# Moving one query projection of each attention group out of the tail and into the first step of the group that uses it

A Trainium2 kernel in raw Bass, reviewed for correctness before it was run.

## The reference

~~~python
import numpy as np
import jax
import jax.numpy as jnp
def _softmax(x, axis=-1):
    return jax.nn.softmax(x, axis=axis)
def _gelu(x):
    return jax.nn.gelu(x, approximate=True)
def _silu(x):
    return jax.nn.silu(x)
def _sigmoid(x):
    return jax.nn.sigmoid(x)
def _layernorm(x, axis=-1, eps=1e-05):
    m = jnp.mean(x, axis=axis, keepdims=True)
    v = jnp.var(x, axis=axis, keepdims=True)
    return (x - m) / jnp.sqrt(v + eps)
def _scatter_add(tgt, idx, src, axis=0):
    return tgt.at[idx].add(src)
def _segment_sum(src, seg, n):
    return jax.ops.segment_sum(src, seg, n)
kernel_name = 'mk_sandwich_d1_jaxref_r8_ff4c01'
def setup_inputs(seed: int=0):
    np.random.seed(seed)
    _w = jnp.asarray
    def _L0_attn_setup():
        import jax, jax.numpy as jnp
        import numpy as np
        B, S, EMB = (2, 256, 512)
        NHEADS, KVHEADS, HEAD_D = (32, 8, 128)
        SPLITS = (NHEADS * HEAD_D, KVHEADS * HEAD_D, KVHEADS * HEAD_D)
        key = jax.random.key(seed)
        k1, k2, k3 = jax.random.split(key, 3)
        q = jax.random.normal(k1, (B, S, EMB), dtype=jnp.float32)
        w_qkv = jax.random.normal(k2, (sum(SPLITS), EMB), dtype=jnp.float32) * 0.02
        w_dense = jax.random.normal(k3, (EMB, NHEADS * HEAD_D), dtype=jnp.float32) * 0.02
        return {'q': q, 'w_qkv': w_qkv, 'w_dense': w_dense}
    _L0_attn_in = _L0_attn_setup()
    def _L0_ffn_setup():
        import jax, jax.numpy as jnp
        import numpy as np
        BS = 128
        FP8_MAX = 448.0
        def act_quant(x):
            T, K = x.shape
            xb = x.reshape(T, K // BS, BS)
            amax = jnp.max(jnp.abs(xb), axis=-1)
            scale = amax / FP8_MAX + 1e-12
            xq = (xb / scale[:, :, None]).reshape(T, K)
            return (xq, scale)
        def linear_dsv3(x, wq, w_scale):
            T, K = x.shape
            N = wq.shape[0]
            xq, xs = act_quant(x)
            xdq = (xq.reshape(T, K // BS, BS) * xs[:, :, None]).reshape(T, K)
            wdq = (wq.reshape(N // BS, BS, K // BS, BS) * w_scale[:, None, :, None]).reshape(N, K)
            return xdq @ wdq.T
        key = jax.random.key(seed)
        ks = jax.random.split(key, 4)
        DIM, INTER = (512, 1792)
        def make_qweight(k, n, m):
            w = jax.random.normal(k, (n, m), dtype=jnp.float32) * 0.02
            wb = w.reshape(n // BS, BS, m // BS, BS)
            amax = jnp.max(jnp.abs(wb), axis=(1, 3))
            scale = amax / FP8_MAX + 1e-12
            wq = (wb / scale[:, None, :, None]).reshape(n, m)
            return (wq, scale)
        x = jax.random.normal(ks[0], (2, 128, DIM), dtype=jnp.float32)
        w1, w1_scale = make_qweight(ks[1], INTER, DIM)
        w3, w3_scale = make_qweight(ks[2], INTER, DIM)
        w2, w2_scale = make_qweight(ks[3], DIM, INTER)
        return {'x': x, 'w1': w1, 'w1_scale': w1_scale, 'w3': w3, 'w3_scale': w3_scale, 'w2': w2, 'w2_scale': w2_scale}
    _L0_ffn_in = _L0_ffn_setup()
    _d = {'L0_attn_q': _L0_attn_in['q'], 'L0_attn_w_qkv': _L0_attn_in['w_qkv'], 'L0_attn_w_dense': _L0_attn_in['w_dense'], 'L0_ffn_w1': _L0_ffn_in['w1'], 'L0_ffn_w1_scale': _L0_ffn_in['w1_scale'], 'L0_ffn_w3': _L0_ffn_in['w3'], 'L0_ffn_w3_scale': _L0_ffn_in['w3_scale'], 'L0_ffn_w2': _L0_ffn_in['w2'], 'L0_ffn_w2_scale': _L0_ffn_in['w2_scale']}
    _x0 = _d['L0_attn_q']
    _d['L0_attn_q'] = jax.random.normal(jax.random.fold_in(jax.random.key(seed), 1), (1, 1024, 512), dtype=_x0.dtype)
    del _x0
    return _d
def reference(L0_attn_q, L0_attn_w_qkv, L0_attn_w_dense, L0_ffn_w1, L0_ffn_w1_scale, L0_ffn_w3, L0_ffn_w3_scale, L0_ffn_w2, L0_ffn_w2_scale):
    def _L0_attn_ref(q, w_qkv, w_dense):
        import jax, jax.numpy as jnp
        import numpy as np
        B, S, EMB = (2, 256, 512)
        NHEADS, KVHEADS, HEAD_D = (32, 8, 128)
        SPLITS = (NHEADS * HEAD_D, KVHEADS * HEAD_D, KVHEADS * HEAD_D)
        Bq, Sq, _ = q.shape
        qkv = q @ w_qkv.T
        qs, ks, vs = jnp.split(qkv, np.cumsum(SPLITS)[:-1], axis=-1)
        G = NHEADS // KVHEADS
        qh = qs.reshape(Bq, Sq, KVHEADS, G, HEAD_D)
        kh = ks.reshape(Bq, Sq, KVHEADS, HEAD_D)
        vh = vs.reshape(Bq, Sq, KVHEADS, HEAD_D)
        scale = 1.0 / jnp.sqrt(jnp.float32(HEAD_D))
        scores = jnp.einsum('bskgd,btkd->bkgst', qh, kh) * scale
        causal = jnp.tril(jnp.ones((Sq, Sq), dtype=bool))
        scores = jnp.where(causal, scores, jnp.finfo(scores.dtype).min)
        probs = jax.nn.softmax(scores, axis=-1)
        attn = jnp.einsum('bkgst,btkd->bskgd', probs, vh)
        attn = attn.reshape(Bq, Sq, NHEADS * HEAD_D)
        return attn @ w_dense.T
    def _L0_ffn_ref(x, w1, w1_scale, w3, w3_scale, w2, w2_scale):
        import jax, jax.numpy as jnp
        import numpy as np
        BS = 128
        FP8_MAX = 448.0
        def act_quant(x):
            T, K = x.shape
            xb = x.reshape(T, K // BS, BS)
            amax = jnp.max(jnp.abs(xb), axis=-1)
            scale = amax / FP8_MAX + 1e-12
            xq = (xb / scale[:, :, None]).reshape(T, K)
            return (xq, scale)
        def linear_dsv3(x, wq, w_scale):
            T, K = x.shape
            N = wq.shape[0]
            xq, xs = act_quant(x)
            xdq = (xq.reshape(T, K // BS, BS) * xs[:, :, None]).reshape(T, K)
            wdq = (wq.reshape(N // BS, BS, K // BS, BS) * w_scale[:, None, :, None]).reshape(N, K)
            return xdq @ wdq.T
        B, S, D = x.shape
        xf = x.reshape(-1, D)
        g = linear_dsv3(xf, w1, w1_scale)
        u = linear_dsv3(xf, w3, w3_scale)
        h = jax.nn.silu(g) * u
        y = linear_dsv3(h, w2, w2_scale)
        return y.reshape(B, S, D)
    x = L0_attn_q
    x = x + _layernorm(_L0_attn_ref(_layernorm(x, axis=-1), L0_attn_w_qkv, L0_attn_w_dense), axis=-1)
    x = x + _layernorm(_L0_ffn_ref(_layernorm(x, axis=-1), L0_ffn_w1, L0_ffn_w1_scale, L0_ffn_w3, L0_ffn_w3_scale, L0_ffn_w2, L0_ffn_w2_scale), axis=-1)
    return x
_drawn_inputs = setup_inputs
def setup_inputs(seed=0):
    import zlib
    import numpy as np
    out = dict(_drawn_inputs(seed))
    spreads = {}
    factors = {}
    for name, (base, spread) in spreads.items():
        noise = np.random.default_rng([zlib.crc32(name.encode()), seed]).standard_normal(out[name].shape)
        drawn = base * np.exp(spread * noise) if base else spread * noise
        out[name] = jnp.asarray(drawn.astype(out[name].dtype))
    for name, factor in factors.items():
        out[name] = (out[name] * factor).astype(out[name].dtype)
    return out
~~~

## The kernel before

This version passed the check below.

Parts that the change does not touch are left out, as marked.

~~~python
from contextlib import ExitStack
import concourse.bass as bass
from concourse import mybir
F32 = mybir.dt.float32
F32R = mybir.dt.float32r
ALU = mybir.AluOpType
ACT = mybir.ActivationFunctionType
AXX = mybir.AxisListType.X
P = 128
BANK = 512
NEG = -1.0e38
EPS = 1e-5
FP8_MAX = 448.0
SCALE_FLOOR = 1e-12
def sandwich_kernel(nc, x, w_attn, w_dense, w_up, w_down, s_up, s_down, out):
    S, D = x.shape
    G = w_attn.shape[0]
    KT = D // P
    WC = w_attn.shape[3]
    HG = WC // P - 2
    NT = S // P
    NH = S // BANK
    C = w_up.shape[0]
    CW = w_up.shape[3] // 2
    CB = CW // P
    SCALE = float(P) ** -0.5
    K_COL, V_COL = HG * P, (HG + 1) * P
    TPB = BANK // P
    assert D == BANK and HG == TPB and HG * P == D and C % 2 == 1 and 2 * CW == BANK and NH == 2
    ORDER = [t for a in range(NT // 2) for t in (a, NT - 1 - a)]
    def p_banks(s):
        return (ORDER[s] + TPB) // TPB
    NORMS = [[("center_y", 2), ("scales", 4)], [("norm_y", 2)], [("center_x1", 3), ("residual", 2)],
             [("norm_x1", 3), ("stat_x1", 2)]]
    def step_items(s, last):
        items, following, two = [], s < NT - 1, p_banks(s) == 2
        shares = [[], [0], [1], []] if two and following else [[], [0, 1], [], [2]] if two else [[], [0], [1], [2, 3]]
        exps = [("E", s, HG - 1)] if s == 1 else []
        exps += [("E", s + 1, h) for h in range(HG - 1 if s == 0 else HG) if following]
        for h in range(HG):
            items.append(("P", s, 0, h))
            if following:
                items.append(("S", s + 1, h))
            elif h == 0 and not last:
                items.append(("K", 0))
            if s == 1 or h >= 1:
                items += exps[:1]
                del exps[:1]
            if s >= 1:
                items += [("Y", s - 1, head) for head in shares[h]]
            if last:
                items += [(kind, s - lag) for kind, lag in NORMS[h] if s >= lag]
        if two:
            if following:
                items += [("P", s, 1, 0), *exps, ("Y", s - 1, 2), ("P", s, 1, 1), ("Y", s - 1, 3),
                          ("P", s, 1, 2), ("PV", s, 0), ("P", s, 1, 3), ("PV", s, 1)]
            else:
                items += [("P", s, 1, 0), ("Y", s - 1, 3), ("P", s, 1, 1), *([] if last else [("Q", 0, 0)]),
                          ("P", s, 1, 2), ("PV", s, 0), ("PV", s, 1), ("P", s, 1, 3)]
        items += exps if not two else []
        if s >= 1:
            items.append(("A", s - 1))
        if last:
            if 1 <= s <= KT or s >= NT - CB:
                items.append(("W", s - 1 if s <= KT else KT + s - (NT - CB)))
            items += [(kind, s - lag) for kind, lag in (("stat_y", 1), ("root_y", 1), ("root_x1", 2), ("quantise", 4))
                      if s >= lag]
        items += [("PV", s, j) for j in range(2 if two else 0, ORDER[s] + 1)]
        items.append(("O", s))
        if not last and 1 <= s <= KT:
            items.append(("W", s - 1))
        return items
    def ending(share):
        return [("K", 1), ("S", 0, 0), ("VT", 1), ("S", 0, 1), ("Q", 1, 0), ("V", 1), ("S", 0, 2), ("S", 0, 3), *share,
                ("E", 0, 0), ("E", 0, 1), ("Q", 1, 1), ("E", 0, 2), ("E", 0, 3), ("Q", 1, 2), ("Q", 1, 3)]
    PROLOGUE = [*(("X", i) for i in range(TPB)), ("K", 0), ("X", 4), ("VT", 0), ("X", 5), ("Q", 0, 0), ("X", 6),
                ("V", 0), ("X", 7), ("Q", 0, 1), ("Q", 0, 2), ("Q", 0, 3)] + ending([])
    GROUP = ([item for s in range(NT) for item in step_items(s, False)]
             + [("VT", 0), *(("Y", NT - 1, h) for h in range(HG - 1)), ("V", 0), ("Q", 0, 1), ("Q", 0, 2), ("Q", 0, 3)]
             + ending([("Y", NT - 1, HG - 1)]) + [("A", NT - 1), ("D",)])
    LAST_GROUP = [item for s in range(NT) for item in step_items(s, True)]
    def turns(items):
        return [item for item in items if item[0] in ("X", "K", "Q", "VT", "V", "P")]
    def copies(items):
        return [item for item in turns(items) if item[0] != "VT"]
    class Part:
        def __init__(self, items, g, uses, hi_copies):
            self.items, self.g, self.uses, self.hi_copies = items, g, uses, hi_copies
            self.first = items is PROLOGUE
            self.turn = {item: k for k, item in enumerate(turns(items))}
            self.copy = {item: k for k, item in enumerate(copies(items))}
            ring = [item for item in turns(items) if item[0] != "X"]
            self.bank = {item: k % 2 for k, item in enumerate(ring)}
        def place(self, item):
            if item[0] == "X":
                return psS[:, item[1] % 4 // 2, item[1] % 2 * BANK:(item[1] % 2 + 1) * BANK]
            return psT[:, self.bank[item], :]
        def before(self, item):
            same = [k for other, k in self.turn.items() if k < self.turn[item]
                    and (other[0] == item[0] == "X" and other[1] % 4 == item[1] % 4
                         or "X" not in (other[0], item[0]) and self.bank[other] == self.bank[item])]
            return max(same) + 1 if same else 0
        def use(self, item):
            return self.uses + self.turn[item]
        def hi(self, item):
            return self.hi_copies + self.copy[item] + 1
    T_PRO, T_GROUP = len(turns(PROLOGUE)), len(turns(GROUP))
    H_PRO, H_GROUP = len(copies(PROLOGUE)), len(copies(GROUP))
    T_LAST = T_PRO + (G - 1) * T_GROUP
    T_ATT = T_LAST + len(turns(LAST_GROUP))
    H_ATT = H_PRO + (G - 1) * H_GROUP + len(copies(LAST_GROUP))
    assert (T_PRO - NT) % 2 == 0 and T_GROUP % 2 == 0 and T_ATT % 2 == 0
    def prologue():
        return Part(PROLOGUE, -1, 0, 0)
    def group(g):
        return Part(GROUP, g, T_GROUP * g + T_PRO, H_GROUP * g + H_PRO)
    def last_group():
        return Part(LAST_GROUP, G - 1, T_LAST, H_PRO + (G - 1) * H_GROUP)
    with ExitStack() as ctx:
        def sb(name, shape, dt=F32):
            return ctx.enter_context(nc.sbuf_tensor(name, shape, dt))
        def sem(name):
            return ctx.enter_context(nc.semaphore(name))
        xnT_hi = sb("xnT_hi", [P, KT, S], F32R)
        xnT_lo_at = nc.sbuf_base
        xnT = [xnT_hi, sb("xnT_lo", [P, KT, S], F32R)]
        w = [sb(f"w_{p}", [P, KT, WC], F32R) for p in ("hi", "lo")]
        qT = [sb(f"qT_{p}", [P, HG, S], F32R) for p in ("hi", "lo")]
        kT = [sb(f"kT_{p}", [P, S], F32R) for p in ("hi", "lo")]
        v = [sb(f"v_{p}", [P, NT, P], F32R) for p in ("hi", "lo")]
        wd = [sb(f"wd_{p}", [P, HG, D], F32R) for p in ("hi", "lo")]
        pT = [sb(f"pT_{p}", [P, NT, BANK], F32R) for p in ("hi", "lo")]
        oT = [sb(f"oT_{p}", [P, BANK], F32R) for p in ("hi", "lo")]
        probs = sb("probs", [P, HG, S])
        vt = sb("vt", [P, BANK])
        xt = probs[:].rearrange("p h (u d) -> p (h u) d", d=D)
        y = sb("y", [P, NT, D])
        raw = sb("raw", [P, KT * WC])
        mask = sb("mask", [P, S])
        ident = sb("ident", [P, P])
        s_up_b = sb("s_up_b", [P, s_up.shape[1]])
        s_down_b = sb("s_down_b", [P, s_down.shape[1]])
        negmax = sb("negmax", [P, HG])
        lsum = sb("lsum", [P, HG])
        rsum = sb("rsum", [P, HG])
        st = sb("st", [P, 2, 6])
        mv = sb("mv", [P, NT, 2])
        mv1 = sb("mv1", [P, NT, 2])
        rstd = sb("rstd", [P, NT])
        rstd1 = sb("rstd1", [P, NT])
        nmean = sb("nmean", [P, NT])
        nmean1 = sb("nmean1", [P, NT])
        half = sb("half", [P, 1])
        amax = sb("amax", [P, 2, KT])
        qs = sb("qs", [P, 2, KT])
        qr = sb("qr", [P, 2, KT])
        hmax = sb("hmax", [P, 2, CB])
        hs = sb("hs", [P, 2, CB])
        hr = sb("hr", [P, 2, CB])
        x1 = nc.alloc_sbuf_tensor_at("x1", [P, NT, D], F32, offset=xnT_lo_at)
        xn1T = [xnT_hi[:], pT[1][:].rearrange("p j c -> p (j c)").rearrange("p (k s) -> p k s", k=KT)]
# ... lines 162 to 167 left out
        UPC = KT * 2 * CW
        raw_up = raw[:, 0:UPC].rearrange("p (k c) -> p k c", k=KT)
        raw_down = raw[:, UPC:UPC + CB * D].rearrange("p (k d) -> p k d", k=CB)
        psS = ctx.enter_context(nc.psum_tensor("psS", [P, 2, S], F32))
        psT = ctx.enter_context(nc.psum_tensor("psT", [P, 2, BANK], F32))
        psOY = ctx.enter_context(nc.psum_tensor("psOY", [P, 2, BANK], F32))
# ... lines 174 to 198 left out
        xn1_ready = sem("xn1_ready")
        t_full = sem("t_full")
        t_hi = sem("t_hi")
        t_done = sem("t_done")
        s_full = sem("s_full")
        s_done = sem("s_done")
# ... lines 205 to 226 left out
        z_ready = sem("z_ready")
        fin_ready = sem("fin_ready")
        last_ready = sem("last_ready")
        block = ctx.enter_context(nc.Block())
        def score_offset(i):
            return P if (i + 1) * P > BANK and (i + 1) * P % BANK == P else 0
        def softmax_count(part, s, h):
            return (part.g + (1 if s == 0 else 0)) * (NT * HG) + s * HG + h + 1
        def behind(item):
            back = {len(turns(p)) - 1 - turns(p).index(item) for p in (PROLOGUE, GROUP)}
            assert len(back) == 1
            return back.pop()
        def tile_of(t, i):
            return t[:, :, i * P:(i + 1) * P]
        def free_size(ap):
            return ap.shape[1] * (ap.shape[2] if len(ap.shape) == 3 else 1)
        def turned(item):
            kind, *a = item
            if kind == "X":
                return [tile_of(t, a[0]) for t in xnT]
            if kind == "K":
                return [t[:, a[0] * BANK:(a[0] + 1) * BANK] for t in kT]
            if kind == "Q":
                return [t[:, a[1], a[0] * BANK:(a[0] + 1) * BANK] for t in qT]
            if kind == "V":
                return [t[:, a[0] * TPB:(a[0] + 1) * TPB, :] for t in v]
            s, b, h = a
            return [t[:, b * TPB:min((b + 1) * TPB, ORDER[s] + 1), h * P:(h + 1) * P] for t in pT]
        def split_passes(a, b):
            (a_hi, a_lo), (b_hi, b_lo) = a, b
            return [(a_hi, b_hi), (a_hi, b_lo), (a_lo, b_hi)]
        @block.sync
        def _(sp):
            for i in range(NT):
                sp.dma_start(xt[:, i, :], x[i * P:(i + 1) * P, :]).then_inc(x_in[i], 16)
                for k in {2: (0,), 3: (1, 2, 3)}.get(i, ()):
                    sp.dma_start(raw_w[:, k, :], w_attn[0][:, k, :]).then_inc(w0_in[k], 16)
            for table, source in ((s_up_b, s_up), (s_down_b, s_down)):
                sp.dma_start(table[:], source.broadcast_to([P, source.shape[1]])).then_inc(scales_in, 16)
            sp.wait_ge(raw_free, 1)
            sp.dma_start(raw_wd, w_dense[0]).then_inc(wd_in, 16)
            with sp.Fori(0, G - 1) as g:
                sp.wait_ge(raw_free, 2 * g + 2)
                sp.dma_start(raw_w, w_attn[g + 1]).then_inc(w_in, 16)
                sp.wait_ge(raw_free, 2 * g + 3)
                sp.dma_start(raw_wd, w_dense[g + 1]).then_inc(wd_in, 16)
            sp.wait_ge(raw_free, 2 * G)
            sp.dma_start(raw_up, w_up[0]).then_inc(ffn_in, 16)
            sp.dma_start(raw_down, w_down[0]).then_inc(ffn_in, 16)
            sp.wait_ge(t_full, T_LAST)
            for i in ORDER:
                sp.dma_start(x1[:, i, :], x[i * P:(i + 1) * P, :]).then_inc(x_in[i], 16)
            with sp.Fori(1, C) as c:
                sp.wait_ge(raw_free, 2 * G + c)
                sp.dma_start(raw_up, w_up[c]).then_inc(ffn_in, 16)
                sp.dma_start(raw_down, w_down[c]).then_inc(ffn_in, 16)
            for s, i in enumerate(ORDER):
                if s < NT - 1:
                    sp.wait_ge(fin_ready, s + 1)
                else:
                    sp.wait_ge(last_ready, 1)
                sp.dma_start(out[i * P:(i + 1) * P, :], x1[:, i, :]).then_inc(out_done, 16)
            sp.wait_ge(out_done, 16 * NT)
        @block.gpsimd
        def _(pool):
            STEP_GROUP = HG + KT
            STEP_FFN = (G - 1) * STEP_GROUP + HG
            PIECES = KT + CB
            def inverse_root(rs, means, i, stat, done):
                pool.wait_ge(stat, i + 1)
                nc.gpsimd.tensor_tensor(rs[:, i:i + 1], means[:, i, 1:2], half[:], ALU.pow).then_inc(done, 1)
            def split(parts, source, step, done):
                wait_apart()
                nc.gpsimd.tensor_scalar(parts[0], source, 1.0, 1.0, ALU.mult, ALU.mult).then_inc(pool_step, 1)
                pool.wait_ge(pool_step, step)
                nc.gpsimd.tensor_tensor(parts[1], source, parts[0].bitcast(F32), ALU.subtract).then_inc(done, 1)
            def wait_apart():
                pool.sem_inc(pool_passed, 1)
            def norm_head(part, s, h):
                pool.wait_ge(r_done, softmax_count(part, s, h))
                wait_apart()
                cols = (ORDER[s] + 1) * P
                nc.gpsimd.tensor_scalar(probs[:, h, 0:cols], probs[:, h, 0:cols], rsum[:, h:h + 1], 1.0,
                                        ALU.mult, ALU.mult).then_inc(p_ready, 1)
            def w0_lo(k):
                pool.wait_ge(w0_hi, k + 1)
                nc.gpsimd.tensor_tensor(w[1][:, k, :], raw_w[:, k, :], w[0][:, k, :].bitcast(F32),
                                        ALU.subtract).then_inc(w_ready, 1)
            def split_projections(g, k):
                split([t[:, k, :] for t in w], raw_w[:, k, :], (g - 1) * STEP_GROUP + HG + k + 1, w_ready)
                if k == KT - 1:
                    pool.wait_ge(w_ready, g * KT + KT)
                    pool.sem_inc(raw_free, 1)
            def split_dense(g):
                pool.wait_ge(wd_in, 16 * g + 16)
                for h in range(HG):
                    split([t[:, h, :] for t in wd], raw_wd[:, h, :], g * STEP_GROUP + h + 1, wd_ready)
                pool.wait_ge(wd_ready, g * HG + HG)
                pool.sem_inc(raw_free, 1)
            def prepare(c, slot, k):
                if k < KT:
                    source, parts = raw_up[:, k, :], [t[:, k, 0:2 * CW] for t in (w, qT)[slot]]
                    table, at, n, done = s_up_b, c * (KT * 2 * CB) + k * 2 * CB, 2 * CB, up_ready
                else:
                    source, parts = raw_down[:, k - KT, :], [t[:, slot * CB + k - KT, :] for t in down_w]
                    table, at, n, done = s_down_b, c * (CB * D // P) + (k - KT) * (D // P), D // P, down_ready
# ... lines 333 to 351 left out
            def feed_forward_chunk(c, slot, following):
                for i in range(NT):
                    quantise_hidden(c * NT + i, i % 2)
                    if following:
                        if i == 0:
                            pool.wait_ge(ffn_in, 32 * c + 64)
                            pool.wait_ge(gu_full, c * NT)
                        if i == KT:
                            pool.wait_ge(d_full, c * NT)
                        if i < PIECES:
                            prepare(c + 1, 1 - slot, i)
                    elif i >= 2:
                        finish(i - 2)
            def finish(s):
                if s < NT:
                    inverse_root(rstd, mv, s, stat_fin, rstd_fin)
                if s >= 1:
                    i = ORDER[s - 1]
                    pool.wait_ge(z_ready, s)
                    nc.gpsimd.tensor_tensor(x1[:, i, :], x1[:, i, :], y[:, i, :], ALU.add).then_inc(fin_ready, 1)
            nc.gpsimd.memset(half[:], -0.5).then_inc(const_ready, 1)
            nc.gpsimd.memset(ident[:], 0.0).then_inc(const_ready, 1)
            nc.gpsimd.memset(mask[:], 0.0).then_inc(const_ready, 1)
            pool.wait_ge(const_ready, 3)
            nc.gpsimd.affine_select(out=ident[:], in_=ident[:], compare_op=ALU.not_equal, fill=1.0, base=0,
                                    pattern=[[-1, P]], channel_multiplier=1).then_inc(const_ready, 1)
            nc.gpsimd.affine_select(out=mask[:, S - P:S], in_=mask[:, S - P:S], compare_op=ALU.is_ge, fill=NEG,
                                    base=0, pattern=[[-1, P]], channel_multiplier=1).then_inc(const_ready, 1)
            for i in range(NT):
                inverse_root(rstd, mv, i, stat_x, rstd_x)
                if i == TPB - 2:
                    w0_lo(0)
                if i == TPB - 1:
                    for k in range(1, KT - 1):
                        w0_lo(k)
            pool.wait_ge(w_ready, KT)
            pool.sem_inc(raw_free, 1)
            nc.gpsimd.memset(y[:], 0.0).then_inc(const_ready, 1)
            split_dense(0)
            for h in range(HG):
                norm_head(prologue(), 0, h)
            with pool.Fori(0, G - 1) as g:
                part = group(g)
                for kind, *args in part.items:
                    if kind == "E":
                        norm_head(part, *args)
                    elif kind == "W":
                        if args == [0]:
                            pool.wait_ge(w_in, 16 * g + 16)
                            pool.wait_ge(t_full, part.uses)
                        split_projections(g + 1, *args)
                    elif kind == "D":
                        pool.wait_ge(y_full, g * NT + NT)
                        split_dense(g + 1)
            def root_y(s):
                inverse_root(rstd, mv, s, stat_y, rstd_y)
            def root_x1(s):
                inverse_root(rstd1, mv1, s, stat_x1, rstd_x1)
            def quantise_tile(s):
                pool.wait_ge(scaled, s + 1)
                quantise(y[:, ORDER[s], :], qs[:, s % 2, :], qr[:, s % 2, :], xn1_ready)
            part = last_group()
            for kind, *args in part.items:
                if kind == "E":
                    norm_head(part, *args)
                elif kind == "W":
                    if args == [0]:
                        pool.wait_ge(scales_in, 32)
                        pool.wait_ge(ffn_in, 32)
                        pool.wait_ge(t_full, T_LAST)
                    if args == [KT]:
                        pool.wait_ge(s_full, G * NT * HG)
                    prepare(0, 0, *args)
                elif kind == "root_y":
                    root_y(*args)
                elif kind == "root_x1":
                    root_x1(*args)
                elif kind == "quantise":
                    quantise_tile(*args)
            root_y(NT - 1)
            quantise_tile(NT - 4)
            root_x1(NT - 2)
            for n in range(NT):
                quantise_hidden(n, n % 2)
                if n < 3:
                    quantise_tile(NT - 3 + n)
                if n == 0:
                    root_x1(NT - 1)
                if n == 1:
                    pool.wait_ge(ffn_in, 64)
                if 1 <= n <= PIECES:
                    prepare(1, 1, n - 1)
            with pool.Fori(0, (C - 3) // 2) as r:
                for e in range(2):
                    feed_forward_chunk(2 * r + 1 + e, (1 + e) % 2, True)
            feed_forward_chunk(C - 2, 1, True)
            feed_forward_chunk(C - 1, 0, False)
            for s in (NT - 2, NT - 1):
                finish(s)
        @block.scalar
        def _(act):
            def hi_of_turn(dst, bank, count):
                act.wait_ge(t_full, count)
                src = bank[:, 0:free_size(dst)]
                if len(dst.shape) == 3:
                    src = src.rearrange("p (a b) -> p a b", b=P)
                nc.scalar.copy(dst, src).then_inc(t_hi, 1)
            def exponentials(part, s, h):
                act.wait_ge(s_done, 2 + softmax_count(part, s, h))
                row = probs[:, h, 0:(ORDER[s] + 1) * P]
                nc.scalar.activation(row, row, ACT.Exp, bias=negmax[:, h:h + 1], scale=-1.0,
                                     accum_out=lsum[:, h:h + 1]).then_inc(e_done, 1)
            def center(dst, src, negmean, s, stat):
                act.wait_ge(stat, s + 1)
                nc.scalar.activation(dst, src, ACT.Identity, bias=negmean[:, s:s + 1]).then_inc(centered, 1)
            def norm(dst, rs, s, root, uses, done):
                act.wait_ge(centered, uses)
                act.wait_ge(root, s + 1)
                nc.scalar.activation(dst, dst, ACT.Copy, scale=rs[:, s:s + 1]).then_inc(done, 1)
# ... lines 471 to 480 left out
            def attention(part):
                for item in part.items:
                    kind, *args = item
                    if item in part.copy:
                        hi_of_turn(turned(item)[0], part.place(item), part.use(item) + 1)
                        if kind == "X" and args[0] < KT:
                            act.wait_ge(w0_in[args[0]], 16)
                            nc.scalar.copy(w[0][:, args[0], :], raw_w[:, args[0], :]).then_inc(w0_hi, 1)
# ... lines 489 to 502 left out
            with act.Fori(0, G - 1) as g:
                attention(group(g))
            attention(last_group())
            for n in range(NT + 1):
                if n >= 1:
                    silu_gate(n - 1, (n - 1) % 2)
                for i in ((0, 1) if n == 0 else (n + 1,)):
                    if i < NT:
                        hi_of_turn(tile_of(xn1T[0], ORDER[i]), psT[:, i % 2, :], T_ATT + i + 1)
                if n < 3:
                    for kind, s in ((("center_y", NT - 2), ("norm_y", NT - 2), ("center_x1", NT - 3), ("norm_x1", NT - 3)),
# ... lines 514 to 525 left out
        def _(dve):
# ... lines 527 to 531 left out
            def lo_part(dst, psum, hi):
                return nc.vector.tensor_tensor(dst, psum, hi.bitcast(F32), ALU.subtract)
            def lo_of_turn(parts, bank, count):
                dve.wait_ge(t_hi, count)
                src = bank[:, 0:free_size(parts[1])]
                if len(parts[1].shape) == 3:
                    src = src.rearrange("p (a b) -> p a b", b=P)
                lo_part(parts[1], src, parts[0]).then_inc(t_done, 1)
            def masked_max(part, s, h):
                dve.wait_ge(s_full, softmax_count(part, s, h))
# ... lines 542 to 551 left out
            def attention(part):
                for item in part.items:
# ... lines 554 to 560 left out
                    if kind == "VT":
                        dve.wait_ge(t_full, part.use(item) + 1)
                        nc.vector.tensor_copy(vt[:], part.place(item)).then_inc(t_done, 1)
                    elif item in part.copy:
                        lo_of_turn(turned(item), part.place(item), part.hi(item))
# ... lines 566 to 640 left out
            def lo_of_hidden(n, slot):
                dve.wait_ge(ht_hi, n + 1)
                lo_part(hT[1][:, slot, :], psS[:, slot, BANK:BANK + CW], hT[0][:, slot, :]).then_inc(ht_done, 1)
            def add_down(n, s, first):
                dve.wait_ge(d_full, n + 1)
                tile, bank = y[:, ORDER[s], :], psOY[:, s % 2, :]
                if first:
                    nc.vector.tensor_copy(tile, bank).then_inc(d_done, 1)
                else:
                    nc.vector.tensor_tensor(tile, bank, tile, ALU.add).then_inc(d_done, 1)
            dve.sem_inc(s_done, 2)
            dve.sem_inc(o_done, 1)
# ... lines 653 to 659 left out
            with dve.Fori(0, G - 1) as g:
                attention(group(g))
            attention(last_group())
            for n in range(NT + 1):
                if n >= 1:
                    make_hidden(n - 1, (n - 1) % 2)
                for i in ((0, 1) if n == 0 else (n + 1,)):
                    if i < NT:
                        lo_of_turn([tile_of(t, ORDER[i]) for t in xn1T], psT[:, i % 2, :], H_ATT + i + 1)
                    if NT - 2 <= i < NT:
                        link(nc.vector.memset(y[:, ORDER[i], :], 0.0))
                if n == 0:
                    add_projection(last_group(), NT - 1)
                    output_statistics(NT - 1)
                if n >= 2:
# ... lines 675 to 701 left out
            for m in range(2 * NT):
                feed_forward_step((C - 2) * NT + m, m)
                if m == 2 * NT - 1:
                    lo_of_hidden(C * NT - 1, 1)
                if m - 2 >= NT:
                    finish(m - 2 - NT)
            for s in (NT - 2, NT - 1):
                add_down((C - 1) * NT + s, s, False)
                finish(s)
            finish(NT)
        @block.tensor
        def _(pe):
            def product(dst, pieces, **flags):
                terms = [t for lhs, rhs in pieces for t in split_passes(lhs, rhs)]
                for k, (a, b) in enumerate(terms):
                    last = nc.tensor.matmul(dst, a, b, start=(k == 0), stop=(k == len(terms) - 1))
                return last
            def turn_bank(part, item):
                if not part.first:
                    pe.wait_ge(t_done, part.use(item) - 1)
                elif part.before(item):
                    pe.wait_ge(t_done, part.before(item))
                return part.place(item)
            def project(part, item, col, half, first=False):
                bank = turn_bank(part, item)
                for m in range(KT):
                    if first and (m == 0 or not part.first):
                        pe.wait_ge(w_ready, KT if part.first else (part.g + 1) * KT + m + 1)
                    terms = split_passes([t[:, m, col:col + P] for t in w],
                                         [t[:, m, half * BANK:(half + 1) * BANK] for t in xnT])
                    for k, (a, b) in enumerate(terms):
                        last = nc.tensor.matmul(bank, a, b, start=(m == 0 and k == 0), stop=(m == KT - 1 and k == 2))
                last.then_inc(t_full, 1)
            def turn_tile(bank, src, ready, count):
                pe.wait_ge(ready, count)
                for m in range(KT):
                    last = nc.tensor.transpose(bank[:, m * P:(m + 1) * P], src[:, m * P:(m + 1) * P], ident[:])
                last.then_inc(t_full, 1)
            def turn_values(part, item):
                bank = turn_bank(part, item)
                pe.wait_ge(t_done, part.use(("VT", item[1])) + 1)
                for m in range(TPB):
                    last = nc.tensor.transpose(bank[:, m * P:(m + 1) * P], vt[:, m * P:(m + 1) * P], ident[:])
                last.then_inc(t_full, 1)
            def scores(part, s, h):
                i = ORDER[s]
                if s == 0 and h == 0:
                    pe.wait_ge(t_done, part.use(("Q", 0, HG - 1)) + 1)
                if s == 1:
                    pe.wait_ge(t_done, part.uses - behind(("Q", 1, h)))
                pe.wait_ge(s_done, softmax_count(part, s, h))
                at, key = score_offset(i), 0
                while key < (i + 1) * P:
                    cols = max(2 * P, min(BANK - (at + key) % BANK, (i + 1) * P - key))
                    last = product(psS[:, h % 2, at + key:at + key + cols],
                                   [([t[:, h, i * P:(i + 1) * P] for t in qT], [t[:, key:key + cols] for t in kT])])
                    key += cols
                last.then_inc(s_full, 1)
            def turn_probs(part, item):
                _, s, b, h = item
                bank = turn_bank(part, item)
                if b == 0:
                    pe.wait_ge(p_ready, part.g * (NT * HG) + s * HG + h + 1)
                for j in range(b * TPB, min((b + 1) * TPB, ORDER[s] + 1)):
                    last = nc.tensor.transpose(bank[:, (j % TPB) * P:(j % TPB + 1) * P],
                                               probs[:, h, j * P:(j + 1) * P], ident[:])
                last.then_inc(t_full, 1)
            def weighted_values(part, s, j):
                if j == 0:
                    pe.wait_ge(o_done, part.g * NT + s + 1)
                if j % TPB == 0:
                    pe.wait_ge(t_done, part.use(("P", s, j // TPB, HG - 1)) + 1)
                for k, (a, b) in enumerate(split_passes([t[:, j, :] for t in v], [t[:, j, :] for t in pT])):
                    last = nc.tensor.matmul(psO, a, b, start=(j == 0 and k == 0), stop=(j == ORDER[s] and k == 2))
                if j == ORDER[s]:
                    last.then_inc(o_full, 1)
            def output_share(part, s, h):
                g = part.g
                if h == 0:
                    pe.wait_ge(o_done, g * NT + s + 2)
                    pe.wait_ge(y_done, g * NT + s + 1)
                    if s == 0:
                        pe.wait_ge(wd_ready, g * HG + HG)
                terms = split_passes([t[:, h * P:(h + 1) * P] for t in oT], [t[:, h, :] for t in wd])
                for k, (a, b) in enumerate(terms):
                    last = nc.tensor.matmul(psY, a, b, start=(h == 0 and k == 0), stop=(h == HG - 1 and k == 2))
                if h == HG - 1:
                    last.then_inc(y_full, 1)
            def attention(part):
                for item in part.items:
                    kind, *args = item
                    if kind == "X":
                        turn_tile(turn_bank(part, item), xt[:, args[0], :], xn_ready, args[0] + 1)
                    elif kind == "K":
                        if part.first:
                            pe.wait_ge(t_done, part.use(("X", (args[0] + 1) * TPB - 1)) + 1)
                        project(part, item, K_COL, args[0], first=(args[0] == 0))
                    elif kind == "VT":
                        project(part, item, V_COL, args[0])
# ... lines 801 to 835 left out
            with pe.Fori(0, G - 1) as g:
                attention(group(g))
            attention(last_group())
            for n in range(NT + 1):
                if n >= 1:
                    if n == 1:
                        pe.wait_ge(up_ready, KT)
                        pe.wait_ge(s_done, G * NT * HG + 2)
                    pe.wait_ge(t_done, T_ATT + n)
                    gate_up(n - 1, (n - 1) % 2, ORDER[n - 1], up_place[0])
                for i in ((0, 1) if n == 0 else (n + 1,)):
                    if i < NT:
                        pe.wait_ge(t_done, T_ATT + i - 1)
                        turn_tile(psT[:, i % 2, :], y[:, ORDER[i], :], xn1_ready, i + 1)
                if n == 0:
                    for h in range(HG):
                        output_share(last_group(), NT - 1, h)
                if n >= 3:
                    if n == 3:
# ... lines 855 to 859 left out
            with pe.Fori(0, (C - 1) // 2) as r:
                for m in range(2 * NT):
# ... lines 862 to 866 left out
                    if m % NT == 2:
                        pe.wait_ge(down_ready, (2 * CB) * r + (2 + m // NT) * CB)
                    down(n - 2, m % 2, parity if m % NT >= 2 else 1 - parity)
                    turn_hidden(n - 1, (m - 1) % 2)
            turn_hidden(C * NT - 1, 1)
            down(C * NT - 2, 0, (C - 1) % 2)
            down(C * NT - 1, 1, (C - 1) % 2)
def kernel(L0_attn_q, L0_attn_w_qkv, L0_attn_w_dense, L0_ffn_w1, L0_ffn_w1_scale, L0_ffn_w3, L0_ffn_w3_scale,
# ... lines 875 to 879 left out
    S, D = x.shape
    KT, G, HG, C = D // P, 8, 4, 7
# ... lines 882 to 888 left out
    F = w1.shape[0]
    CW = F // C
    CB = CW // P
# ... lines 892 to 898 left out
    for name, a in (("x", x), ("w_attn", w_attn), ("w_dense", w_dense), ("w_up", w_up), ("w_down", w_down),
                    ("s_up", s_up), ("s_down", s_down)):
        arrays[f"in_{name}"] = np.ascontiguousarray(a)
        args.append(nc.dram_tensor(f"in_{name}", a.shape, F32, kind="ExternalInput").ap())
    args.append(nc.dram_tensor("result", (S, D), F32, kind="ExternalOutput").ap())
# ... lines 904 to 907 left out
~~~

## The change

The last query projection, head 3 over the second half of the sequence, leaves the prologue and the tail of each group. It now runs in step 0 of the group that consumes it, between the score products of step 1, so the tail is shorter and the tensor engine has independent work in a latency-bound step. The two-bank transpose ring gets its parity from the prologue's length, because the prologue now has an odd number of ring uses. The waits that protect the projection weights, the low half of the normalised input and the score operand are restated in terms of the moved item.

~~~diff
--- before.py
+++ after.py
@@ -27,8 +27,9 @@
     K_COL, V_COL = HG * P, (HG + 1) * P
     TPB = BANK // P
     assert D == BANK and HG == TPB and HG * P == D and C % 2 == 1 and 2 * CW == BANK and NH == 2
     ORDER = [t for a in range(NT // 2) for t in (a, NT - 1 - a)]
+    LAST_Q = ("Q", 1, HG - 1)
     def p_banks(s):
         return (ORDER[s] + TPB) // TPB
     NORMS = [[("center_y", 2), ("scales", 4)], [("norm_y", 2)], [("center_x1", 3), ("residual", 2)],
              [("norm_x1", 3), ("stat_x1", 2)]]
@@ -40,8 +41,10 @@
         for h in range(HG):
             items.append(("P", s, 0, h))
             if following:
                 items.append(("S", s + 1, h))
+                if s == 0 and h == 1:
+                    items.append(LAST_Q)
             elif h == 0 and not last:
                 items.append(("K", 0))
             if s == 1 or h >= 1:
                 items += exps[:1]
@@ -71,9 +74,9 @@
             items.append(("W", s - 1))
         return items
     def ending(share):
         return [("K", 1), ("S", 0, 0), ("VT", 1), ("S", 0, 1), ("Q", 1, 0), ("V", 1), ("S", 0, 2), ("S", 0, 3), *share,
-                ("E", 0, 0), ("E", 0, 1), ("Q", 1, 1), ("E", 0, 2), ("E", 0, 3), ("Q", 1, 2), ("Q", 1, 3)]
+                ("E", 0, 0), ("E", 0, 1), ("Q", 1, 1), ("E", 0, 2), ("E", 0, 3), ("Q", 1, 2)]
     PROLOGUE = [*(("X", i) for i in range(TPB)), ("K", 0), ("X", 4), ("VT", 0), ("X", 5), ("Q", 0, 0), ("X", 6),
                 ("V", 0), ("X", 7), ("Q", 0, 1), ("Q", 0, 2), ("Q", 0, 3)] + ending([])
     GROUP = ([item for s in range(NT) for item in step_items(s, False)]
              + [("VT", 0), *(("Y", NT - 1, h) for h in range(HG - 1)), ("V", 0), ("Q", 0, 1), ("Q", 0, 2), ("Q", 0, 3)]
@@ -89,9 +92,9 @@
             self.first = items is PROLOGUE
             self.turn = {item: k for k, item in enumerate(turns(items))}
             self.copy = {item: k for k, item in enumerate(copies(items))}
             ring = [item for item in turns(items) if item[0] != "X"]
-            self.bank = {item: k % 2 for k, item in enumerate(ring)}
+            self.bank = {item: (k if self.first else RING_PRO + k) % 2 for k, item in enumerate(ring)}
         def place(self, item):
             if item[0] == "X":
                 return psS[:, item[1] % 4 // 2, item[1] % 2 * BANK:(item[1] % 2 + 1) * BANK]
             return psT[:, self.bank[item], :]
@@ -104,13 +107,14 @@
             return self.uses + self.turn[item]
         def hi(self, item):
             return self.hi_copies + self.copy[item] + 1
     T_PRO, T_GROUP = len(turns(PROLOGUE)), len(turns(GROUP))
+    RING_PRO = T_PRO - NT
     H_PRO, H_GROUP = len(copies(PROLOGUE)), len(copies(GROUP))
     T_LAST = T_PRO + (G - 1) * T_GROUP
     T_ATT = T_LAST + len(turns(LAST_GROUP))
     H_ATT = H_PRO + (G - 1) * H_GROUP + len(copies(LAST_GROUP))
-    assert (T_PRO - NT) % 2 == 0 and T_GROUP % 2 == 0 and T_ATT % 2 == 0
+    assert T_GROUP % 2 == 0 and T_ATT % 2 == 0
     def prologue():
         return Part(PROLOGUE, -1, 0, 0)
     def group(g):
         return Part(GROUP, g, T_GROUP * g + T_PRO, H_GROUP * g + H_PRO)
@@ -272,9 +276,9 @@
                 sp.dma_start(raw_wd, w_dense[g + 1]).then_inc(wd_in, 16)
             sp.wait_ge(raw_free, 2 * G)
             sp.dma_start(raw_up, w_up[0]).then_inc(ffn_in, 16)
             sp.dma_start(raw_down, w_down[0]).then_inc(ffn_in, 16)
-            sp.wait_ge(t_full, T_LAST)
+            sp.wait_ge(t_full, last_group().use(LAST_Q) + 1)
             for i in ORDER:
                 sp.dma_start(x1[:, i, :], x[i * P:(i + 1) * P, :]).then_inc(x_in[i], 16)
             with sp.Fori(1, C) as c:
                 sp.wait_ge(raw_free, 2 * G + c)
@@ -397,9 +401,9 @@
                         norm_head(part, *args)
                     elif kind == "W":
                         if args == [0]:
                             pool.wait_ge(w_in, 16 * g + 16)
-                            pool.wait_ge(t_full, part.uses)
+                            pool.wait_ge(t_full, part.use(LAST_Q) + 1)
                         split_projections(g + 1, *args)
                     elif kind == "D":
                         pool.wait_ge(y_full, g * NT + NT)
                         split_dense(g + 1)
@@ -417,9 +421,9 @@
                 elif kind == "W":
                     if args == [0]:
                         pool.wait_ge(scales_in, 32)
                         pool.wait_ge(ffn_in, 32)
-                        pool.wait_ge(t_full, T_LAST)
+                        pool.wait_ge(t_full, part.use(LAST_Q) + 1)
                     if args == [KT]:
                         pool.wait_ge(s_full, G * NT * HG)
                     prepare(0, 0, *args)
                 elif kind == "root_y":
@@ -747,9 +751,10 @@
                 i = ORDER[s]
                 if s == 0 and h == 0:
                     pe.wait_ge(t_done, part.use(("Q", 0, HG - 1)) + 1)
                 if s == 1:
-                    pe.wait_ge(t_done, part.uses - behind(("Q", 1, h)))
+                    q = ("Q", 1, h)
+                    pe.wait_ge(t_done, part.use(q) + 1 if q == LAST_Q else part.uses - behind(q))
                 pe.wait_ge(s_done, softmax_count(part, s, h))
                 at, key = score_offset(i), 0
                 while key < (i + 1) * P:
                     cols = max(2 * P, min(BANK - (at + key) % BANK, (i + 1) * P - key))
~~~

## The check

The check is the build for the chip, then a run in the instruction-level simulator with its race detector on. The run must end, and the outputs must be finite and agree with the reference within bounds. The ways it can end:

A. it passes
B. a data race: two accesses to the same memory (SBUF, PSUM or DRAM) that nothing orders, a PSUM bank conflict among them
C. a semaphore race: a wait that different increments can meet, or an increment or clear that is not ordered with a wait and can change what the wait sees
D. deadlock or hang: instructions wait on each other for ever, whether the build finds the cycle, the simulator stops, or the run times out
E. NaN or inf turns up in an output or on the way
F. wrong values: finite, but they differ from the reference by more than the check allows
G. a read of memory that was never written or still holds another tile's data, or an access out of bounds
H. the build refuses the kernel: no space, an operand or instruction that the hardware rules do not allow, or a check of the builder such as low-precision accumulation
I. the chip stops the program with an error

## The review, before the run

Sizes: NT=8, HG=KT=TPB=4, G=8, `ORDER`=[0,7,1,6,2,5,3,4].

**Counts.** The prologue's turns drop from 22 to 21, so `T_PRO`=21 and `RING_PRO`=13. GROUP loses `Q 1 3` from its ending and gains it in step 0, so `T_GROUP` stays 48+14=62. LAST_GROUP gains one and has 49. `T_LAST`=21+7·62=455 and `T_ATT`=504, the same as before. Copies are 19, 60 and 49, so `H_ATT`=488, which matches the scalar engine's increments. LAST_Q occurs once per group, so no dictionary key collides. It runs in seven loop trips and once in the last group, which makes eight.

**Ring parity in psT.** The prologue ring covers k=0..12 and ends in bank 0. The group starts at (13+0)%2=1, and 62 is even, so every trip keeps that parity. The last group's 49 uses run from bank 1 to bank 1. The tail then takes `psT[:, i % 2, :]` from bank 0 at ring index 496. Outside the prologue each use u waits for `t_done` at u-1, and the bank's previous user is u-2. At the first seam P(0,0,0) has use 21 and waits for 20, which covers Q(1,1), the last user of bank 1. No bank conflict follows.

**Score operands.** Step 0 turns are P0, P1, LAST_Q, P2, P3, so `use(LAST_Q)` = uses+2. S(1,3) waits for uses+3. That covers the vector engine's low part, and the high part through `t_hi`. For the other heads `behind` gives 3, 1 and 0 in both PROLOGUE and GROUP, so the assert holds and uses-behind is exact. K1 precedes Q(1,0), so kT is covered. Later odd steps follow S(1,3) in tensor-engine order. S(0,h) reads tile 0, in the first half only.

**Weights.** LAST_Q reads `w` of its own group. The first overwrite is W(0) in step 1, which now waits on `part.use(LAST_Q) + 1`. In the last group `prepare(0, 0, ...)` writes `w` behind the same wait. K0 for the next group still waits on `w_ready`.

**xnT_lo and x1.** The x1 load overwrites xnT_lo. The sync engine now waits for `last_group().use(LAST_Q) + 1` = 458, after the last read. xnT_hi is rewritten only after `T_ATT`.

**qT reuse.** The previous readers of head 3's second half are the prior group's scores up to S(7,3). These precede LAST_Q on the tensor engine, and the copy waits on `t_full`. Later reuse of qT by the feed-forward weights comes after all attention scores, S(1,3) behind its wait among them.

**Deadlock, the place that deserves the least trust.**
- Tensor order in step 0 is P0, S(1,0), P1, S(1,1), LAST_Q, P2, S(1,2), P3, S(1,3).
- LAST_Q needs only P0 drained, P2 needs P1, and P3 and S(1,3) need LAST_Q.
- S(1,2) and S(1,3) need the maxima of S(1,0) and S(1,1), which the vector engine takes before it drains LAST_Q.
- The scalar engine copies LAST_Q before E(1,0), and LAST_Q does not depend on E(1,0).
- The pool engine reaches W(0) after E(1,3). PE passes LAST_Q using only E(0,·) results, so there is no cycle.
- The sync engine issues the feed-forward loads before its new wait, so the pool engine's `ffn_in` wait is met.

**Semaphore ownership.** `t_full`, `t_hi` and `t_done` each keep one incrementing engine in program order.

**Build.** `RING_PRO` is bound before any `Part` is made. The conditional expression in `scores` never calls `behind(LAST_Q)`, which would be absent from PROLOGUE. Loop waits remain affine in g.

**Numerics.** The products and their splits are the same, only issued later. Every copy of `LAST_Q` is full width, so it reads no unwritten bytes.

The remaining risk is the tensor engine's elided dispatch of a `Q` item. It served the same item kind in every loop trip before, and LAST_GROUP uses the same `attention` functions.

A 0.93, B 0.02, C 0.01, D 0.02, E 0.00, F 0.01, G 0.00, H 0.01, I 0.00

Forecast: A

## The result

The version passed the check.

## Which parts matter

Each of these was run through the same check:

- the change without its part at lines 276 to 401 (from `sp.wait_ge(t_full, T_LAST)`) of the kernel before: failed with a data race ("RaceCondition: Single-core race (core 0) / WRITE(x1_49) without proper synchronization with prior op READ(xnT_lo) which is PE instruction #4717, but this WRITE is only synchronized with PE instructions through #4692. The current op is SDMA packets on HWDGE queue of SP (qSPDynamicHW) engines 0,1,2,3,4,5,6,7,8,9,10,11,12,13,14,15 (#32 on engine 0). / Prior Instruction I-5257 :  PE Matmult out=[dt.float32@psT_set+512:[[1024, 128], [1, 512]]] in=[dt.float32r@xnT_lo_set+3584:[[4096, 128], [1, 512]], dt.float32r@w_hi_set+2688:[[3072, 128], [1, 128]]] start_ten")
- the change without its part at lines 421 to 751 (from `pool.wait_ge(t_full, T_LAST)`) of the kernel before: was refused by the build ("ValueError: ('Q', 1, 3) is not in list /   line 841, in _: attention(group(g)) /   line 810, in attention: scores(part, *args)")

## Why

**The x1 load over xnT_lo.** `x1` is allocated at `offset=xnT_lo_at`, so this DMA destroys the operand that the moved projection reads. The sync engine now runs `sp.wait_ge(t_full, last_group().use(LAST_Q) + 1)`. `T_LAST` is 455 and `LAST_Q` is the third turn of the last group, so the wait is 458.

The first run with a part left out decides this one. With the old wait of 455 the detector reports `WRITE(x1_49) without proper synchronization with prior op READ(xnT_lo)`. The reader is PE #4717, and the write is ordered only through #4692.

The offsets name the reader. `w_hi_set+2688` is 3·768+384, which is m=3, head 3. `xnT_lo_set+3584` is 3·1024+512, which is m=3, second half.

The gap also counts out. After the tail's Q(1,2) come one transpose, six score products, one transpose and six score products. The m=3 high-by-low pass is then the eleventh product of `LAST_Q`. That makes 25 and agrees with 4717−4692, if only PE array instructions are numbered there.

**The waits on w.** `pool.wait_ge(t_full, part.use(LAST_Q) + 1)` stands before W(0) in the loop and in the last group. The first run also reverted the loop's wait, yet the race it reports is on x1.

The code suggests why. The pool engine reaches W(0) only after `norm_head` for E(1,3), which waits on `r_done`. That count belongs to S(1,3), which follows `LAST_Q` on the tensor engine. The lines that raise `r_done` are left out, and one report does not exclude other races, so the redundancy is not settled. Reverting only these two waits: not run.

**The score operand.** S(1,3) waits for `part.use(q) + 1`, that is uses+3. The second run kept the old expression and the build stopped at `ValueError: ('Q', 1, 3) is not in list`, because PROLOGUE no longer holds that item. This shows that the lookup had to go, not that the new count is needed. The pool wait reverted with it was never exercised.

P(0,0,3) just before S(1,3) already waits in `turn_bank` for uses+4−1, the same value. Placing `LAST_Q` one head later would make its use uses+3. S(1,3) would then need uses+4 and that cover would be gone (not run).

**The psT ring.** The prologue now makes 13 ring uses. `(k if self.first else RING_PRO + k) % 2` puts the group's first use in bank 1, after the prologue's last use in bank 0. The reported reader writes `psT_set+512`, bank 1, which matches (13+2)%2.

Plain `k % 2` would have put P(0,0,0) in the bank of Q(1,2) while waiting only for `t_done` 20. That leaves use 20 possibly undrained (not run). `T_GROUP` of 62 keeps the parity over the trips. The 49 last-group turns end in bank 1, so the tail's `psT[:, i % 2, :]` starts at bank 0 correctly.

**qT reuse.** The copy into head 3's second half waits on `LAST_Q`'s own `t_full` increment. The previous readers, through S(7,3) of the group before, precede it in tensor-engine order.

**No cycle.** In the code shown, the ring wait of `LAST_Q` itself asks for P(0,0,0) drained and nothing later. It stands before P(0,0,2) and P(0,0,3), which wait on their predecessors. The completed run agrees.

## On a chip

The moved projection raises `t_full` once, on its last product, to stand for all twelve. The Trainium skill, "TensorE: Matmul & The Clock Gate", says matmuls start and end in program order, which supports that on a chip. Nothing shown measures whether the move saves time there, or how the float32r products come out there.

## The review in hindsight

The forecast was right. The deciding step was to find every buffer whose reuse had been timed by the end of the old tail, and to restate each wait in numbers. The review named the x1 overlay with xnT_lo and gave the new count as 458. The first run with a part left out shows that the change needs this wait. Its ring count, 13 uses and hence bank 1 first, agrees with the bank in the tool's message.

The review placed the least trust in a deadlock, and its argument there held. The places where a slip is shown to break the kernel are the wait of the x1 load and the lookup in `scores`.

The review did not say which of the new waits other waits may already cover. It noted that the pool engine reaches W(0) after E(1,3), but did not draw the consequence that the score chain may already order W(0) behind `LAST_Q`. It also noted that P(0,0,3) and S(1,3) both need `LAST_Q`, but did not say that P(0,0,3)'s ring wait therefore equals the wait of S(1,3). Neither omission touched the verdict.

## What to carry to other kernels

When work moves from the end of one phase into the next, list every buffer it reads or writes and find each wait that used the phase boundary to mean "the last use is done". Look first at memory that another tensor overlays and that a DMA queue rewrites, since what holds such a load behind another engine's reads is the waits of the engine that issues it; here the stale boundary count was a reported race. Also search for helpers that look the moved item up in the old list, because one left behind stopped the build.
